# A change to a kernel

A Trainium2 kernel in raw Bass. Each change is traced through the code before it is run; then its result is given, and at the end why.

## The inputs

The reference program's inputs, by name, type and shape:

~~~text
x: float32 [32, 56, 128]
ctx_1024: float32 [32, 1500, 128]
L0_attn_w_qkv: float32 [128, 384]
L0_attn_proj_matrix: float32 [16, 8, 32]
L0_attn_w_out: float32 [128, 128]
L0_attn_b_out: float32 [128]
L0_xattn_Wq: float32 [128, 128]
L0_xattn_bq: float32 [128]
L0_xattn_Wk: float32 [128, 128]
L0_xattn_bk: float32 [128]
L0_xattn_Wv: float32 [128, 128]
L0_xattn_bv: float32 [128]
L0_xattn_Wo: float32 [128, 128]
L0_xattn_bo: float32 [128]
L0_ffn_W1: float32 [128, 512]
L0_ffn_b1: float32 [512]
L0_ffn_quantum_phases: float32 [512]
L0_ffn_quantum_weights_real: float32 [512]
L0_ffn_quantum_weights_imag: float32 [512]
L0_ffn_W2: float32 [512, 128]
L0_ffn_b2: float32 [128]
~~~

## The kernel

This version passes the check below. Parts that the changes do not touch are left out, as marked.

~~~python
from contextlib import ExitStack
import numpy as np
import concourse.bass as bass
from concourse import mybir
F32 = mybir.dt.float32
F16 = mybir.dt.float16
ALU = mybir.AluOpType
ACT = mybir.ActivationFunctionType
AX = mybir.AxisListType
P = 128
B, N, D = 32, 56, 128
S = 1500
# ... lines 13 to 15 left out
SLOT = 64
QUADS = B // 8
QT = 8 * SLOT
G = 4
GC = 4 * N
HQ = H * N
KP = 125
KT = S // KP
KC = 3
CH = S // KC
MB = HQ // P
NM = MB * KC
# ... lines 28 to 30 left out
RING = 3
KVW = 33
# ... lines 33 to 41 left out
_at = 0
for _name, _w in (("ident", P), ("wqT", P), ("wkT", P), ("wv", P), ("proj", H * FEAT), ("w_out", P),
                  ("WqT", P), ("bq", 1), ("maskKV", 32), ("rows", 3 * P),
                  ("WkT", P), ("WvT", P), ("WoT", P), ("WoSlots", 4 * P), ("selA", P),
                  ("selB", P), ("maskQ", 4), ("maskM", H), ("W1", FF), ("W2", FF),
                  ("bk", 1), ("bv", 1), ("b1", 4), ("theta", 4), ("wr", 4), ("wi", 4)):
    PACK[_name] = (_at, _w)
    _at += _w
PACKW = _at
PACK_FIRST = PACK["WkT"][0]
def wait_past(engine, semaphore, count):
    if not isinstance(count, int) or count > 0:
# ... lines 54 to 83 stand in the diff
        def w(name):
            at, width = PACK[name]
            return pack[:, at:at + width]
        row_at = PACK["rows"][0]
        shared = {
            "pack": pack, "w": w, "ident": w("ident"), "wslots": w("WoSlots").rearrange("p (s n) -> p s n", s=4),
            "b_out_row": pack[0:1, row_at:row_at + P],
            "bo_row": pack[0:1, row_at + P:row_at + 2 * P],
            "b2_row": pack[0:1, row_at + 2 * P:row_at + 3 * P],
        }
        for name, shape in (("eps", [P, 1]), ("b2_all", [P, P]), ("x_all", [P, QUADS, 4 * D]),
                            ("u_bias", [P, 4]), ("s_coef", [P, 4])):
# ... lines 96 to 99 left out
def ln_stats(dve, src, stats, mv, sems, q):
    stats_done, var_ready, settled = sems
    for p in range(4):
        last = dve.bn_stats(stats[:, p, :], src[:, p * D:(p + 1) * D])
    last.then_inc(stats_done, 1)
    dve.wait_ge(stats_done, q + 1)
    settle(dve, settled)
    for p in range(4):
        last = dve.bn_aggr(mv[:, p, :], stats[:, p, :])
    last.then_inc(var_ready, 1)
def ln_apply(dve, src, dst, mv, std, rstd, std_ready, rstd_ready, q):
    dve.wait_ge(std_ready, q + 1)
    dve.reciprocal(rstd[:, :], std[:, :]).then_inc(rstd_ready, 1)
    dve.wait_ge(rstd_ready, q + 1)
    for p in range(4):
        last = dve.tensor_scalar(dst[:, p * D:(p + 1) * D], src[:, p * D:(p + 1) * D],
                                 mv[:, p, 0:1], rstd[:, p:p + 1], ALU.subtract, ALU.mult)
    return last
def decoder_block(nc, ctx_dram, x_dram, pack_dram, out_dram, m):
    pack, w, ident, eps, b2_all, wslots = (m[k] for k in ("pack", "w", "ident", "eps", "b2_all", "wslots"))
# ... lines 120 to 126 stand in the diff
            return stack.enter_context(nc.sbuf_tensor(name, shape, dt))
        def sem(name):
            return stack.enter_context(nc.semaphore(name))
        wqp, wkp = sb("wqp", [P, H * FEAT]), sb("wkp", [P, H * FEAT])
        WkH, WkL = sb("WkH", [P, P], F16), sb("WkL", [P, P], F16)
        WvH, WvL = sb("WvH", [P, P], F16), sb("WvL", [P, P], F16)
        ones = sb("ones", [P, P])
        eps_z = sb("eps_z", [P, 1])
        b_all = sb("b_all", [P, P])
        xq = sb("xq", [P, 4 * D])
        xres = sb("xres", [P, 4 * D])
        xT = sb("xT", [P, QT])
# ... lines 139 to 150 left out
        qh = sb("qh", [P, B * SLOT], F16)
        ql = sb("ql", [P, B * SLOT], F16)
        q_stack = sb("q_stack", [96, G, B * SLOT], F16)
# ... lines 154 to 175 left out
        YO = banks[7]
# ... lines 177 to 179 left out
        kh, kl = sb("kh", [P, S], F16), sb("kl", [P, S], F16)
# ... lines 181 to 185 left out
        mx = sb("mx", [P, NM])
# ... lines 187 to 189 left out
        o_sb = sb("o_sb", [P, 2, GC])
        r_sb = sb("r_sb", [P, 2, GC])
        o_n = sb("o_n", [P, 4, 2, SLOT])
        c_loaded, c_hi, c_split = [sem("c_loaded0"), sem("c_loaded1")], sem("c_hi"), sem("c_split")
        ready = {k: sem(f"unit_{k}") for k in "TKVMRY"}
# ... lines 195 to 199 left out
        o_copied, r_inv, o_ready, y_added = sem("o_copied"), sem("r_inv"), sem("o_ready"), sem("y_added")
# ... lines 201 to 210 left out
                                                  for what in ("stats", "var", "std", "rstd"))
        x2_done, x2T_ps, x2T_sb, x2b_done, h_ps = (sem("x2_done"), sem("x2T_ps"), sem("x2T_sb"), sem("x2b_done"),
                                                   sem("h_ps"))
        turns_ready, whole_ready, frac_ready, sine_ready = (sem("turns_ready"), sem("whole_ready"),
                                                            sem("frac_ready"), sem("sine_ready"))
        z_ready, hid_ready, f_ps, y_done, out_ready, stored = (sem("z_ready"), sem("hid_ready"), sem("f_ps"),
                                                               sem("y_done"), sem("out_ready"), sem("stored"))
        UNITS = QUADS * G
        LAST = QUADS - 1
        W1, W2 = w("W1"), w("W2").rearrange("p (g n) -> p g n", g=G)
        out_view = out_dram.rearrange("(q p e) n d -> q e n p d", q=QUADS, e=2)
        X2T_BANK, F_BANK = banks[4], banks[5]
# ... lines 223 to 229 stand in the diff
            def _(sp):
                sp.dma_start(pack[:, 0:PACK_FIRST], pack_dram[:, 0:PACK_FIRST]).then_inc(pack_first, 16)
                sp.wait_ge(x_zeroed, 1)
                for e in range(2):
                    sp.dma_start(x_pairs[SLOT * e:SLOT * e + N, 0:4, :], x_view[e, :, 0:4, :]
                                 ).then_inc(x_first, 16)
                sp.dma_start(pack[:, PACK_FIRST:], pack_dram[:, PACK_FIRST:]).then_inc(pack_rest, 16)
                for e in range(2):
                    sp.dma_start(x_pairs[SLOT * e:SLOT * e + N, 4:, :], x_view[e, :, 4:, :]
                                 ).then_inc(x_rest, 16)
                def load(n, buf):
# ... lines 241 to 244 left out
                def stack_q(q):
# ... lines 246 to 250 left out
                    for c, part in enumerate((qh, ql, qh)):
# ... lines 252 to 257 left out
                def stack_k(n, u):
                    sp.wait_ge(kl_done, (n + 1) * KC)
                    settle(sp, sp_settled)
                    for c, part in enumerate((kh, kh, kl)):
# ... lines 262 to 277 left out
                def body(b, u, stage2, load4):
                    if load4:
                        sp.wait_ge(c_split, b + 3)
                        settle(sp, sp_settled)
                        load(b + 4, u)
                    if stage2:
                        wait_past(sp, s_ready, b * KT)
                        settle(sp, sp_settled)
                        stack_k(b + 1, 1 - u)
                        place_m(b + 1, 1 - u)
                for b in range(2):
                    body(b, b, True, True)
                with sp.Fori(1, (B - 4) // 2) as i:
                    for u in range(2):
                        body(i * 2 + u, u, True, True)
                for b in range(B - 4, B):
                    body(b, b % 2, b + 1 < B, b + 4 < B)
                for q in range(QUADS):
                    sp.wait_ge(out_ready, q + 1)
                    for e in range(2):
                        sp.dma_start(out_view[q, e, :, :, :],
                                     x_all[SLOT * e:SLOT * e + N, q, :].rearrange("r (p d) -> r p d", p=4)
# ... lines 300 to 302 left out
            def _(pool):
# ... lines 304 to 333 left out
                def split(n, buf, half):
                    pool.wait_ge(c_loaded[buf], half * 16 + 16)
# ... lines 336 to 341 left out
                def diag_q(n, u):
                    q = q_stack[0:96, :, bass.ds(n * SLOT, N)].rearrange("p g (o n) -> p g o n", o=1)
                    nc.gpsimd.tensor_tensor(
                        q_diag[u][0:96, :].rearrange("p (g h n) -> p g h n", g=G, h=4),
                        q.to_broadcast([96, G, 4, N]),
                        w("maskQ")[0:96, :].rearrange("p (o h e) -> p o h e", o=1, e=1).to_broadcast([96, G, 4, N]),
                        ALU.mult).then_inc(qd_ready, 1)
                def max_q(n, u):
                    q = qh[:, bass.ds(n * SLOT, N)].rearrange("p (o n) -> p o n", o=1)
                    nc.gpsimd.tensor_tensor(
                        q_max[u][:, :].rearrange("p (h n) -> p h n", h=H), q.to_broadcast([P, H, N]),
                        w("maskM").rearrange("p (h o) -> p h o", o=1).to_broadcast([P, H, N]),
                        ALU.mult).then_inc(qm_ready, 1)
# ... lines 355 to 366 left out
                pool.wait_ge(ready["T"], 3)
                split(1, 1, 0)
                pool.wait_ge(ready["T"], 6)
                split(2, 0, 1)
                pool.wait_ge(q_stacked, 192 * QUADS)
                def body(b, pair, u, s1, s2, s3):
                    if s2:
                        wait_past(pool, s_ready, b * KT)
                        settle(pool, pool_settled)
                        diag_q(b + 1, 1 - u)
                    if s1:
                        pool.wait_ge(ready["M"], (b + 1) * NM)
                        settle(pool, pool_settled)
                        max_q(b + 2, u)
                    if s3:
                        pool.wait_ge(ready["T"], b * 3 + 9)
                        split(b + 3, 1 - u, pair + 1 + u)
                for b in range(2):
                    body(b, 0, b, True, True, True)
                with pool.Fori(1, (B - 4) // 2) as i:
                    for u in range(2):
                        body(i * 2 + u, i, u, True, True, True)
                for b in range(B - 4, B):
                    body(b, b // 2, b % 2, b + 2 < B, b + 1 < B, b + 3 < B)
# ... lines 391 to 404 left out
            def _(act):
                for i, dst in enumerate((wqp, wkp)):
# ... lines 407 to 409 left out
                def front(q, back):
# ... lines 411 to 424 left out
                    nc.scalar.activation(den[:, :], banks[3], ACT.Identity, bias=eps_z[:, 0:1]).then_inc(den_done, 1)
# ... lines 426 to 430 left out
                    nc.scalar.copy(x1T[:, :], banks[0]).then_inc(x1T_sb, 1)
                def q_hi(q):
                    act.wait_ge(q_ps, q + 1)
                    nc.scalar.activation(qh[:, bass.ds(q * QT, QT)], banks[1], ACT.Identity,
                                         bias=w("bq")).then_inc(qh_done, 1)
                def exp(b, t):
                    act.wait_ge(s_ready, b * KT + t + 1)
                    wait_past(act, pv_done, b * KT + t - PBUF + 1)
                    nc.scalar.activation(probs[0:KP, t % PBUF, :].rearrange("p (a c) -> p a c", a=2),
                                         scores[t % 2][0:KP, :, 0:2 * GC], ACT.Exp, scale=SCALE).then_inc(p_ready, 1)
                def v_copy(n, i, u, bank):
# ... lines 442 to 453 stand in the diff
                    front(q, True)
                act.wait_ge(init, INIT)
# ... lines 456 to 469 stand in the diff
                        for kind, i in plans[u][t]:
                            if kind == "V" and s2:
                                v_copy(b + 1, i, 1 - u, ring[slots[u][kind, i]])
                        if not s2:
                            if t == ROOT_STEP:
                                root_f(0, 0, 4 * LAST, 1)
                            if t in X2T_STEPS:
# ... lines 477 to 483 stand in the diff
                                         bias=eps[:, 0:1]).then_inc(ln_std[k], 1)
                def x2_T(q):
                    act.wait_ge(x2T_ps, q + 1)
                    nc.scalar.copy(x2T[:, q, :], X2T_BANK).then_inc(x2T_sb, 1)
                for b in range(2):
                    body(b, b % 2, True, True)
                with act.Fori(1, B // 2 - 1) as i:
                    for u in range(2):
                        body(i * 2 + u, u, True, True)
                for b in range(B - 2, B):
                    body(b, b % 2, b + 2 < B, b + 1 < B)
                def turn(k):
                    act.wait_ge(h_ps, k + 1)
                    wait_past(act, frac_ready, k - 1)
                    nc.scalar.activation(turns[:, k % 2, :], banks[k % G], ACT.Identity,
# ... lines 499 to 526 left out
            def _(pe):
                pe.wait_ge(pack_first, 16)
                for i, name in enumerate(("wqT", "wkT")):
# ... lines 530 to 536 left out
                def x_T(q):
                    pe.wait_ge(xq_ready, q + 1)
                    for p in range(4):
                        last = nc.tensor.transpose(banks[0][:, p * P:(p + 1) * P], xq[:, p * D:(p + 1) * D], ident)
                    last.then_inc(xT_ps, 1)
                def values(q):
                    pe.wait_ge(xT_sb, q + 1)
                    wait_past(pe, aT_done, q)
                    for p in range(4):
                        last = nc.tensor.matmul(banks[1][:, p * P:(p + 1) * P], xT[:, p * P:(p + 1) * P], w("wv"),
                                                start=True, stop=True)
                    last.then_inc(v_ps, 1)
# ... lines 549 to 558 left out
                def key_values(q):
                    pe.wait_ge(v_sb, q + 1)
                    wait_past(pe, xr_done, q)
                    for i in range(2):
                        pe.wait_ge(feat_done, q * 8 + 2 * i + 2)
                        wait_past(pe, kv_sb, q * 2 + i)
                        for p in (2 * i, 2 * i + 1):
                            for e in range(2):
                                rows = slice(SLOT * e, SLOT * e + N)
                                for g in range(G):
                                    at = (4 * (p % 2) + g) * KVW
                                    last = nc.tensor.matmul(banks[6 + e][:, at:at + KVW], kf[rows, p, g * P:(g + 1) * P],
                                                            v_s[rows, p * G + g, :], start=True, stop=True)
                        last.then_inc(kv_ps, 1)
                def attend(q):
                    pe.wait_ge(feat_done, q * 8 + 8)
                    pe.wait_ge(kv_sb, q * 2 + 2)
                    for p in range(4):
                        for e in range(2):
                            tok = slice(p * P + SLOT * e, p * P + SLOT * e + SLOT)
                            for bank, sums in ((banks[2], kvn), (banks[3], kvd)):
                                for g in range(G):
                                    last = nc.tensor.matmul(bank[32 * g:32 * g + 32, tok],
                                                            sums[:, p // 2, e, 4 * (p % 2) + g, :], qf[:, g, tok],
                                                            start=True, stop=True)
                    last.then_inc(at_ps, 1)
                def out_projection(q):
                    pe.wait_ge(aT_done, q + 1)
                    wait_past(pe, kv_sb, q * 2 + 2)
                    for p in range(4):
                        last = nc.tensor.matmul(YO[:, p * P:(p + 1) * P], aT[:, p * P:(p + 1) * P], w("w_out"),
                                                start=True, stop=True)
                    last.then_inc(yo_ps, 1)
                def x1_T(q):
                    pe.wait_ge(x1_done, q + 1)
                    for p in range(4):
                        last = nc.tensor.transpose(banks[0][:, p * P:(p + 1) * P], x1[:, p * D:(p + 1) * D], ident)
                    last.then_inc(x1T_ps, 1)
# ... lines 597 to 617 left out
                def unit(kind, i, n, u, slot, before):
                    if before is not None:
                        held, j, k = before
                        pe.wait_ge(DONE[held], k * PER[held] + j + 1)
                    bank = ring[slot]
                    if kind == "T":
                        if i == 0:
                            pe.wait_ge(c_split, n + 1)
                        out = bank.bitcast(F16).rearrange("p (t k) -> p t k", t=TPB)
                        for j in range(TPB):
                            last = nc.tensor.transpose(out[:, j, :], c_hl[:, i * TPB + j, :], ident16[:, :])
                    elif kind == "K":
                        if i == 0:
                            pe.wait_ge(cT_done, n * 3 + 3)
                        for k, (wt, part) in enumerate(((WkH, 0), (WkH, KT), (WkL, 0))):
                            last = nc.tensor.matmul(bank[:, 0:CH], wt[:, :],
                                                    cT[:, part + 4 * i:part + 4 * i + 4, 0:KP],
                                                    start=(k == 0), stop=(k == 2))
                    elif kind == "V":
                        for j in range(4):
                            for k, (part, wt) in enumerate(((0, WvH), (KT, WvH), (0, WvL))):
                                last = nc.tensor.matmul(bank[:, j * P:(j + 1) * P], cT[:, part + 4 * i + j, :],
                                                        wt[:, :], start=(k == 0), stop=(k == 2))
                    elif kind == "M":
                        r, c = divmod(i, KC)
                        if i == 0:
                            pe.wait_ge(kh_done, n * KC + KC)
                            pe.wait_ge(qm_ready, n + 1)
# ... lines 646 to 660 stand in the diff
                    last.then_inc(ready[kind], 1)
                def score(b, t, u):
                    if t == 0:
                        pe.wait_ge(k_stacked, (b + 1) * 16 * 12)
                        pe.wait_ge(qd_ready, b + 1)
                        pe.wait_ge(m_placed, (b + 1) * 64)
                    wait_past(pe, p_ready, b * KT + t - 1)
                    for g in range(G):
                        last = nc.tensor.matmul(scores[t % 2][:, g // 2, (g % 2) * GC:(g % 2 + 1) * GC],
                                                k_stack[u][0:ROWS, g, t * KP:t * KP + P],
                                                q_diag[u][0:ROWS, g * GC:(g + 1) * GC], start=True, stop=True)
                    last.then_inc(s_ready, 1)
                def pv(b, t, u):
                    if t == 0:
                        pe.wait_ge(v_done, b * 3 + 3)
                        wait_past(pe, o_copied, b)
                    pe.wait_ge(p_ready, b * KT + t + 1)
                    for j in range(G):
                        at = j * GC
                        nc.tensor.matmul(O[32 * j:32 * j + 32, 0:3 * N], v_ext[u][0:KP, t, j, 0:32],
                                         probs[0:KP, t % PBUF, at:at + 3 * N], start=(t == 0), stop=(t == KT - 1),
                                         skip_group_check=True)
                    for j in range(G):
                        at = j * GC
                        last = nc.tensor.matmul(O[32 * j:32 * j + 16, 3 * N:GC], v_ext[u][0:KP, t, j, 32:48],
# ... lines 686 to 697 stand in the diff
                    for t in range(KT):
# ... lines 699 to 708 stand in the diff
                    go("K", 2)
                def x2_T(q):
                    pe.wait_ge(x2_done, q + 1)
                    wait_past(pe, x2T_sb, q)
                    for p in range(4):
                        last = nc.tensor.transpose(X2T_BANK[:, p * P:(p + 1) * P], x_all[:, q, p * D:(p + 1) * D],
                                                   ident)
                    last.then_inc(x2T_ps, 1)
                def hidden(q):
                    pe.wait_ge(x2T_sb, q + 1)
                    for g in range(G):
                        wait_past(pe, z_ready, (q - 1) * G + g + 1)
                        nc.tensor.matmul(banks[g], W1[:, g * P:(g + 1) * P], x2T[:, q, :], start=True,
                                         stop=True).then_inc(h_ps, 1)
                def project(q):
                    pe.wait_ge(hid_ready, (q + 1) * G)
                    wait_past(pe, y_done, q)
                    for p in range(4):
                        for g in range(G):
                            last = nc.tensor.matmul(F_BANK[:, p * P:(p + 1) * P], hid[q % 2][:, g, p * P:(p + 1) * P],
                                                    W2[:, g, :], start=(g == 0), stop=(g == G - 1))
                    last.then_inc(f_ps, 1)
                def prologue(kind, count, n, held):
                    for i in range(count):
                        unit(kind, i, n, n % 2, i % RING, held[i % RING])
                        held[i % RING] = (kind, i, n)
# ... lines 735 to 737 left out
                held = [None] * RING
                prologue("T", 3, 0, held)
                out_projection(QUADS - 1)
                prologue("K", 3, 0, held)
                x1_T(QUADS - 1)
                prologue("V", 3, 0, held)
                queries(QUADS - 1)
                prologue("M", NM, 0, held)
                prologue("T", 3, 1, held)
                prologue("K", 3, 1, held)
                pe.wait_ge(ql_done, QUADS)
                nc.tensor.matmul(banks[1][0:1, 0:P], w("bv"), w("WoT"), start=True, stop=True).then_inc(row_ps, 1)
# ... lines 750 to 767 stand in the diff
                x2_T(LAST)
                project(1)
                hidden(LAST)
                project(2)
                project(LAST)
            @block.vector
            def _(dve):
                dve.memset(c_hl[96:P, :, :], 0.0).then_inc(init, 1)
                dve.wait_ge(row_ps, 1)
                dve.tensor_copy(b_all[:, :], banks[4][:, 0:P]).then_inc(row_done, 1)
                dve.tensor_copy(b2_all[:, :], banks[4][:, P:2 * P]).then_inc(row_done, 1)
# ... lines 779 to 801 left out
                def key_values(q):
                    for i in range(2):
                        dve.wait_ge(kv_ps, q * 2 + i + 1)
                        src = psum[:, 6:8, 0:8 * KVW].rearrange("p e (a c) -> p e a c", a=8)
                        dve.tensor_tensor(kvn[:, i, :, :, :], src[:, :, :, 0:32], mask_kv, ALU.mult)
                        dve.tensor_tensor(kvd[:, i, :, :, :], src[:, :, :, 32:33].to_broadcast([P, 2, 8, 32]), mask_kv,
                                          ALU.mult).then_inc(kv_sb, 1)
# ... lines 809 to 812 left out
                def attend(q):
                    dve.wait_ge(den_done, q + 1)
                    dve.reciprocal(rden[:, :], den[:, :]).then_inc(rden_done, 1)
                    dve.wait_ge(rden_done, q + 1)
                    dve.tensor_tensor(aT[:, :], banks[2], rden[:, :], ALU.mult).then_inc(aT_done, 1)
# ... lines 818 to 835 left out
                for name, hi, lo in (("WkT", WkH, WkL), ("WvT", WvH, WvL)):
                    dve.tensor_tensor(lo[:, :], w(name), hi[:, :], ALU.subtract).then_inc(split_done, 1)
# ... lines 838 to 840 left out
                dve.memset(o_n[:, :, :, :], 0.0).then_inc(init, 1)
                steps = [0]
                def chain(ins):
                    ins.then_inc(c_step, 1)
                    steps[0] += 1
                    dve.wait_ge(c_step, steps[0])
                theta = w("theta")
                n, f0, f1, sn, cs = (ang[:, i, :] for i in range(5))
                chain(dve.tensor_scalar(n, theta, INV2PI, None, ALU.mult))
                chain(dve.tensor_scalar(n, n, ROUND, -ROUND, ALU.add, ALU.add))
                chain(dve.scalar_tensor_tensor(theta_r[:, :], n, -C1, theta, ALU.mult, ALU.add))
                chain(dve.scalar_tensor_tensor(theta_r[:, :], n, -C2, theta_r[:, :], ALU.mult, ALU.add))
                chain(dve.scalar_tensor_tensor(theta_r[:, :], n, -C3, theta_r[:, :], ALU.mult, ALU.add))
                chain(dve.tensor_scalar(f0, theta_r[:, :], INV2PI, None, ALU.mult))
                chain(dve.scalar_tensor_tensor(u_bias[:, :], w("b1"), 0.1 * INV2PI, f0, ALU.mult, ALU.add))
                chain(dve.tensor_scalar(f0, f0, 0.5, -0.5, ALU.min, ALU.max))
                chain(dve.tensor_scalar(f1, f0, 0.25, None, ALU.add))
                chain(dve.tensor_scalar(n, f1, ROUND, -ROUND, ALU.add, ALU.add))
                dve.tensor_tensor(f1, f1, n, ALU.subtract).then_inc(turns_in, 1)
                front(1, True)
                with dve.Fori(2, QUADS) as q:
                    front(q, True)
                def t_copy(n, i, bank):
                    dve.wait_ge(ready["T"], n * 3 + i + 1)
                    if i == 0:
                        wait_past(dve, ready["V"], n * 3)
# ... lines 867 to 877 stand in the diff
                    if i == 0:
                        wait_past(dve, m_fold, n)
                    dve.tensor_reduce(mx[:, i:i + 1], bank[:, 0:CH], AX.X, ALU.max).then_inc(mx_done, 1)
                def m_row(n):
                    dve.wait_ge(mx_done, (n + 1) * NM)
                    dve.tensor_reduce(mrow[:, :], mx[:, :].rearrange("p (r c) -> p r c", c=KC), AX.X,
                                      ALU.max).then_inc(m_fold, 1)
                    dve.wait_ge(m_fold, n + 1)
                    dve.tensor_scalar(m16[:, 0:MB], mrow[:, :], -1.0 / SHIFT, None, ALU.mult).then_inc(m_cast, 1)
# ... lines 887 to 919 stand in the diff
                for i in range(NM):
                    m_max(0, i, ring[i % RING])
                m_row(0)
# ... lines 923 to 929 stand in the diff
                chain(dve.tensor_tensor(ang[:, 5, :], ang[:, 5, :], ang[:, 6, :], ALU.add))
# ... lines 931 to 937 stand in the diff
                                bank = ring[slots[u][kind, i]]
                            if kind == "M" and s2:
                                m_max(b + 1, i, bank)
                                if i == NM - 1:
# ... lines 942 to 964 stand in the diff
                    last.then_inc(ln_stats_done[k], 1)
                def variances(k, pairs, count):
                    dve.wait_ge(ln_stats_done[k], count)
                    for a in pairs:
                        last = dve.bn_aggr(mv_f[:, k, a, :], stats_f[:, a, :])
                    last.then_inc(ln_var[k], 1)
                def invert_std(k, pairs, count):
                    dve.wait_ge(ln_std[k], count)
                    dve.reciprocal(rstd_f[:, k, pairs[0]:pairs[-1] + 1], std_f[:, k, pairs[0]:pairs[-1] + 1]
                                   ).then_inc(ln_rstd[k], 1)
                    dve.wait_ge(ln_rstd[k], count)
                def normalised(k, q):
                    for a in range(4 * q, 4 * q + 4):
                        last = dve.tensor_scalar(x_pairs[:, a, :], x_pairs[:, a, :], mv_f[:, k, a, 0:1],
                                                 rstd_f[:, k, a:a + 1], ALU.subtract, ALU.mult)
                    return last
                body(B - 2, B // 2 - 1, 0, False, True, True)
                early = range(4 * LAST)
                dve.wait_ge(y_added, 4 * LAST)
                stats_of(0, early)
                variances(0, early, 1)
# ... lines 986 to 992 stand in the diff
                    dve.tensor_scalar(whole[:, k % 2, :], turns[:, k % 2, :], ROUND, -ROUND, ALU.add,
                                      ALU.add).then_inc(whole_ready, 1)
                def modulated(k):
                    dve.wait_ge(sine_ready, k + 1)
                    wait_past(dve, hid_ready, k - 1)
                    dve.scalar_tensor_tensor(z[:, k % 2, :], sine[:, k % 2, :], s_coef[:, k % G:k % G + 1],
                                             banks[k % G], ALU.mult, ALU.add).then_inc(z_ready, 1)
                def sum3(q):
                    dve.wait_ge(f_ps, q + 1)
                    dve.wait_ge(x2b_done, q + 1)
                    dve.tensor_tensor(x_all[:, q, :], F_BANK, x_all[:, q, :], ALU.add).then_inc(y_done, 1)
                    dve.wait_ge(y_done, q + 1)
                    pairs = range(4 * q, 4 * q + 4)
                    stats_of(1, pairs)
                    variances(1, pairs, q + 1)
# ... lines 1008 to 1022 stand in the diff
                        variances(0, last_quad, 2)
                    if k == ROOT_UNIT:
                        invert_std(0, last_quad, 2)
                        normalised(0, LAST).then_inc(x2_done, 1)
                    if k >= G and k % G == 3:
                        sum3(k // G - 1)
                invert_std(1, early, 1)
                for q in range(LAST):
                    normalised(1, q).then_inc(out_ready, 1)
                sum3(LAST)
                invert_std(1, last_quad, 2)
                normalised(1, LAST).then_inc(out_ready, 1)
def pack_inputs(i):
# ... lines 1036 to 1040 left out
    t["wqT"][:], t["wkT"][:], t["wv"][:] = wqkv[:, 0:D].T, wqkv[:, D:2 * D].T, wqkv[:, 2 * D:]
# ... lines 1042 to 1044 left out
    for name in ("Wq", "Wk", "Wv", "Wo"):
        t[name + "T"][:] = f["L0_xattn_" + name].T
    for h in range(H):
        j, s = divmod(h, 4)
        at = 32 * j + (8 + 8 * s if s < 3 else 0)
        t["WoSlots"][at:at + HD, s * P:(s + 1) * P] = f["L0_xattn_Wo"].T[h * HD:(h + 1) * HD]
    t["selA"][32 * (part // 32), part] = 1
    t["selB"][32 * (part // 32) + 8, part] = 1
# ... lines 1053 to 1060 left out
    for name, key in (("bq", "L0_xattn_bq"), ("bk", "L0_xattn_bk"), ("bv", "L0_xattn_bv")):
        t[name][:, 0] = f[key]
    for name, key in (("b1", "L0_ffn_b1"), ("theta", "L0_ffn_quantum_phases"),
                      ("wr", "L0_ffn_quantum_weights_real"), ("wi", "L0_ffn_quantum_weights_imag")):
        t[name][:] = f[key].reshape(4, P).T
    for n, key in enumerate(("L0_attn_b_out", "L0_xattn_bo", "L0_ffn_b2")):
        t["rows"][0, n * P:(n + 1) * P] = f[key]
    return np.ascontiguousarray(np.concatenate([t[name] for name in PACK], axis=1))
def kernel(**inputs):
# ... lines 1070 to 1074 left out
    drams = [nc.dram_tensor(name, a.shape, F32, kind="ExternalInput").ap() for name, a in arrays.items()]
    out = nc.dram_tensor("out", (B, N, D), F32, kind="ExternalOutput").ap()
    build(nc, *drams, out)
    return run_bass_kernel_spmd(nc, [arrays], core_ids=[0]).results[0]["out"]
~~~

## The check

Each version is built for the chip and then run in the instruction-level simulator with its race detector on. The run must end, and the outputs must be finite and agree with the reference within bounds. A version can fail by a data race, a semaphore race, a deadlock, NaN or inf, wrong values, a read of memory that it has not written, or a refusal by the build. The simulator fills memory that was never written with NaN and refuses most reads of bytes that still belong to an earlier tile.

## Change 1, to the kernel above

~~~diff
--- before.py
+++ after.py
@@ -54,30 +54,32 @@
         engine.wait_ge(semaphore, count)
 def settle(engine, counter):
     engine.nop().then_inc(counter, 1)
-END_SLOTS = {("R", 0): 2, ("R", 1): 1, ("Y", 0): 2}
+END_SLOT = 2
 ROOT_STEP = 4
 X2T_STEPS = (7, 9)
 ROOT_UNIT = 6
+M_COUNTS = (2, 2, 3, 2, 2, 3, 2, 2, 3)
+V_STEPS, T_STEPS, Y_STEP = (0, 2, 4), (8, 9, 10), 3
 TAIL = [("K", c) for c in range(KC)]
 def unit_plan(u):
     steps = [[] for _ in range(KT)]
     m = 0
-    for t, count in enumerate((2, 1, 2, 2, 2, 3, 3, 3, 3) if u == 0 else (3, 2, 2, 3, 2, 2, 3, 2, 2)):
+    for t, count in enumerate(M_COUNTS, start=1):
         for _ in range(count):
             steps[t].append(("M", m))
             m += 1
+    for i, t in enumerate(V_STEPS):
+        steps[t].append(("V", i))
+    for i, t in enumerate(T_STEPS):
+        steps[t].append(("T", i))
+    steps[0].insert(0, ("R", 0))
     if u == 0:
-        steps[1] = [("R", 0), ("R", 1)] + steps[1]
-        steps[3] = [("Y", 0)] + steps[3]
-    for c, t in enumerate((4, 6, 8) if u == 0 else (3, 5, 7)):
-        steps[t].append(("V", c))
-    steps[9] += [("T", 0), ("T", 1)]
-    steps[10] += [("T", 2)]
+        steps[Y_STEP].insert(0, ("Y", 0))
     return steps
-def ring_slots(u):
-    order = [unit for step in unit_plan(u) for unit in step] + TAIL
-    assert len(order) % RING == 0
-    return {unit: k % RING for k, unit in enumerate(order)}
+def ring_slots():
+    rounds = [[unit for step in unit_plan(u) for unit in step] + TAIL for u in range(2)]
+    assert (len(rounds[0]) + len(rounds[1])) % RING == 0
+    return [{unit: (k + u * len(rounds[0])) % RING for k, unit in enumerate(rounds[u])} for u in range(2)]
 def build(nc, ctx_dram, x_dram, pack_dram, out_dram):
     with ExitStack() as stack:
         pack = stack.enter_context(nc.sbuf_tensor("pack", [P, PACKW], F32))
@@ -120,7 +122,7 @@
     x_all, psum, banks, u_bias, s_coef = (m[k] for k in ("x_all", "psum", "banks", "u_bias", "s_coef"))
     x_pairs = x_all[:, :, :].rearrange("p q (a d) -> p (q a) d", a=4)
     TPB = 8
-    slots = [ring_slots(0), ring_slots(1)]
+    slots = ring_slots()
     plans = [unit_plan(0), unit_plan(1)]
     with ExitStack() as stack:
         def sb(name, shape, dt=F32):
@@ -223,7 +225,7 @@
         scores = [psum[:, 0:2, :], psum[:, 2:4, :]]
         ring = banks[4:7]
         O = banks[7]
-        PER = {"T": 3, "K": 3, "V": 3, "M": NM, "R": 2, "Y": 1}
+        PER = {"T": 3, "K": 3, "V": 3, "M": NM, "R": 1, "Y": 1}
         DONE = {"T": cT_done, "K": kl_done, "V": v_done, "M": mx_done, "R": r_inv, "Y": y_added}
         with nc.Block() as block:
             @block.sync
@@ -442,12 +444,12 @@
                     act.wait_ge(ready["V"], n * 3 + i + 1)
                     nc.scalar.copy(v_ext[u][0:KP, 4 * i:4 * i + 4, :, 8:40],
                                    bank[0:KP, :].rearrange("p (t j c) -> p t j c", t=4, j=G)).then_inc(v_done, 1)
-                def k_hi(n, i):
+                def k_hi(n, i, bank):
                     act.wait_ge(ready["K"], n * 3 + i + 1)
                     if i == 0:
                         wait_past(act, ready["M"], n * NM)
                         wait_past(act, k_stacked, n * 192)
-                    nc.scalar.activation(kh[:, i * CH:(i + 1) * CH], ring[i][:, 0:CH], ACT.Identity,
+                    nc.scalar.activation(kh[:, i * CH:(i + 1) * CH], bank[:, 0:CH], ACT.Identity,
                                          bias=w("bk")).then_inc(kh_done, 1)
                 front(0, False)
                 with act.Fori(1, QUADS) as q:
@@ -456,14 +458,14 @@
                 root(QUADS - 1)
                 x1_T(QUADS - 1)
                 for i in range(3):
-                    k_hi(0, i)
+                    k_hi(0, i, ring[i])
                 q_hi(QUADS - 1)
                 act.wait_ge(turns_in, 1)
                 nc.scalar.activation(ang[:, 3:5, :], ang[:, 1:3, :], ACT.Sin, scale=TWO_PI_BELOW).then_inc(sin_done, 1)
                 for i in range(3):
                     v_copy(0, i, 0, ring[i])
                 for i in range(3):
-                    k_hi(1, i)
+                    k_hi(1, i, ring[i])
                 def body(b, u, s1, s2):
                     for t in range(KT):
                         exp(b, t)
@@ -477,7 +479,7 @@
                                 x2_T(X2T_STEPS.index(t))
                     if s1:
                         for i in range(3):
-                            k_hi(b + 2, i)
+                            k_hi(b + 2, i, ring[slots[u]["K", i]])
                 def root_f(k, lo, hi, count):
                     act.wait_ge(ln_var[k], count)
                     nc.scalar.activation(std_f[:, k, lo:hi], mv_f[:, k, lo:hi, 1], ACT.Sqrt,
@@ -646,15 +648,12 @@
                         last = nc.tensor.matmul(bank[:, 0:CH], q_max[u][:, r * P:(r + 1) * P],
                                                 kh[:, c * CH:(c + 1) * CH], start=True, stop=True)
                     elif kind == "R":
-                        if i == 0:
-                            pe.wait_ge(o_copied, n * 2 + 2)
-                            last = nc.tensor.matmul(bank[:, 0:6 * N], w("selA"), o_sb[:, :, 0:3 * N], start=True,
-                                                    stop=True)
-                        else:
-                            last = nc.tensor.matmul(bank[:, 0:2 * N], w("selB"), o_sb[:, :, 3 * N:GC], start=True,
-                                                    stop=True)
+                        pe.wait_ge(o_copied, n + 1)
+                        nc.tensor.matmul(bank[:, 0:3 * N], w("selA"), o_sb[:, u, 0:3 * N], start=True, stop=True)
+                        last = nc.tensor.matmul(bank[:, 3 * N:GC], w("selB"), o_sb[:, u, 3 * N:GC], start=True,
+                                                stop=True)
                     else:
-                        pe.wait_ge(o_ready, n + 1)
+                        pe.wait_ge(o_ready, n * 2 + 2)
                         for s in range(4):
                             last = nc.tensor.matmul(bank[:, 0:D], o_n[:, s, :, :].rearrange("p e n -> p (e n)"),
                                                     wslots[:, s, :], start=(s == 0), stop=(s == 3))
@@ -686,12 +685,13 @@
                                                 probs[0:KP, t % PBUF, at + 3 * N:at + GC], start=False,
                                                 stop=(t == KT - 1), skip_group_check=True)
                     last.then_inc(pv_done, 1)
-                def body(b, pair, u, s1, s2, epilogue):
-                    held = [("K", c, b + 1) for c in range(KC)]
+                def body(b, pair, u, s1, s2, before):
+                    held = [None] * RING
+                    for c in range(KC):
+                        held[slots[1 - u]["K", c]] = ("K", c, b + 1)
                     def go(kind, i):
-                        n = {"T": b + 2, "K": b + 2, "R": pair - 1, "Y": pair - 1}.get(kind, b + 1)
-                        wanted = {"T": s1, "K": s1, "R": epilogue, "Y": epilogue}.get(kind, s2)
-                        if wanted:
+                        n = {"T": b + 2, "K": b + 2, "R": b - 1, "Y": pair - 1}.get(kind, b + 1)
+                        if {"T": s1, "K": s1, "R": before, "Y": before}.get(kind, s2):
                             slot = slots[u][kind, i]
                             unit(kind, i, n, u if kind in "TK" else 1 - u, slot, held[slot])
                             held[slot] = (kind, i, n)
@@ -699,10 +699,13 @@
                         score(b, t, u)
                         if not s2 and t in X2T_STEPS:
                             x2_T(X2T_STEPS.index(t))
-                        for kind, i in plans[u][t]:
+                        half = (len(plans[u][t]) + 1) // 2
+                        for kind, i in plans[u][t][:half]:
                             go(kind, i)
                         if t:
                             pv(b, t - 1, u)
+                        for kind, i in plans[u][t][half:]:
+                            go(kind, i)
                     go("K", 0)
                     pv(b, KT - 1, u)
                     go("K", 1)
@@ -750,18 +753,17 @@
                 pe.wait_ge(row_done, 3)
                 pe.wait_ge(o_zeroed, 1)
                 for b in range(2):
-                    body(b, 0, b % 2, True, True, False)
+                    body(b, 0, b % 2, True, True, b > 0)
                 with pe.Fori(1, B // 2 - 1) as i:
                     for u in range(2):
-                        body(i * 2 + u, i, u, True, True, u == 0)
+                        body(i * 2 + u, i, u, True, True, True)
                 for b in range(B - 2, B):
-                    body(b, b // 2, b % 2, b + 2 < B, b + 1 < B, b % 2 == 0)
+                    body(b, b // 2, b % 2, b + 2 < B, b + 1 < B, True)
                 pe.wait_ge(p_ready, B * KT)
                 hidden(0)
-                for i in range(2):
-                    unit("R", i, B // 2 - 1, 0, END_SLOTS["R", i], None)
+                unit("R", 0, B - 1, 1, END_SLOT, None)
                 x2_T(LAST - 1)
-                unit("Y", 0, B // 2 - 1, 0, END_SLOTS["Y", 0], None)
+                unit("Y", 0, B // 2 - 1, 0, END_SLOT, None)
                 hidden(1)
                 project(0)
                 hidden(2)
@@ -867,11 +869,11 @@
                         wait_past(dve, ready["K"], n * 3)
                     dve.tensor_copy(cT[:, i * TPB:(i + 1) * TPB, :],
                                     bank.bitcast(F16).rearrange("p (t k) -> p t k", t=TPB)).then_inc(cT_done, 1)
-                def k_lo(n, i):
+                def k_lo(n, i, bank):
                     dve.wait_ge(kh_done, n * 3 + i + 1)
                     if i == 0:
                         wait_past(dve, k_stacked, n * 192)
-                    dve.scalar_tensor_tensor(kl[:, i * CH:(i + 1) * CH], ring[i][:, 0:CH], w("bk"),
+                    dve.scalar_tensor_tensor(kl[:, i * CH:(i + 1) * CH], bank[:, 0:CH], w("bk"),
                                              kh[:, i * CH:(i + 1) * CH], ALU.add, ALU.subtract).then_inc(kl_done, 1)
                 def m_max(n, i, bank):
                     dve.wait_ge(ready["M"], n * NM + i + 1)
@@ -887,33 +889,26 @@
                     dve.wait_ge(m_cast, n + 1)
                     wait_past(dve, m_placed, n * 64)
                     dve.transpose(mT[:, :], m16[:, :]).then_inc(m_ready, 1)
-                def invert(pair, i, bank):
-                    dve.wait_ge(ready["R"], pair * 2 + i + 1)
-                    lo, n = (0, 3 * N) if i == 0 else (3 * N, N)
-                    dve.reciprocal(r_sb[:, :, lo:lo + n], bank[:, 0:2 * n].rearrange("p (e n) -> p e n", e=2)
-                                   ).then_inc(r_inv, 1)
-                def scale_o(pair):
-                    dve.wait_ge(r_inv, pair * 2 + 2)
-                    dve.tensor_tensor(o_n[:, :, :, 0:N].rearrange("p s e n -> p e s n"),
-                                      o_sb[:, :, :].rearrange("p e (s n) -> p e s n", s=4),
-                                      r_sb[:, :, :].rearrange("p e (s n) -> p e s n", s=4),
-                                      ALU.mult).then_inc(o_ready, 1)
+                def invert(b, u, bank):
+                    dve.wait_ge(ready["R"], b + 1)
+                    dve.reciprocal(r_sb[:, u, :], bank[:, 0:GC]).then_inc(r_inv, 1)
+                def scale_o(b, u):
+                    dve.wait_ge(r_inv, b + 1)
+                    dve.tensor_tensor(o_n[:, :, u, 0:N], o_sb[:, u, :].rearrange("p (s n) -> p s n", s=4),
+                                      r_sb[:, u, :].rearrange("p (s n) -> p s n", s=4), ALU.mult).then_inc(o_ready, 1)
                 def add_y(pair, bank):
                     dve.wait_ge(ready["Y"], pair + 1)
                     xs = x_pairs[:, bass.ds(pair, 1), :].rearrange("p o d -> p (o d)")
                     dve.tensor_tensor(xs, bank[:, 0:D], xs, ALU.add).then_inc(y_added, 1)
-                def o_copy(b, pair, u):
+                def o_copy(b, u):
                     dve.wait_ge(pv_done, b * KT + KT)
-                    if u == 0:
-                        wait_past(dve, ready["R"], pair * 2)
-                        wait_past(dve, o_ready, pair)
                     dve.tensor_copy(o_sb[:, u, :], O[:, 0:GC]).then_inc(o_copied, 1)
                 for i in range(3):
                     t_copy(0, i, ring[i])
                 residual(QUADS - 1)
                 normalise(QUADS - 1)
                 for i in range(3):
-                    k_lo(0, i)
+                    k_lo(0, i, ring[i])
                 dve.wait_ge(xr_done, QUADS)
                 dve.memset(O, 0.0).then_inc(o_zeroed, 1)
                 q_lo(QUADS - 1)
@@ -923,7 +918,7 @@
                 for i in range(3):
                     t_copy(1, i, ring[i])
                 for i in range(3):
-                    k_lo(1, i)
+                    k_lo(1, i, ring[i])
                 dve.wait_ge(sin_done, 1)
                 chain(dve.tensor_tensor(ang[:, 5, :], cs, w("wr"), ALU.mult))
                 chain(dve.tensor_tensor(ang[:, 6, :], sn, w("wi"), ALU.mult))
@@ -931,7 +926,7 @@
                 chain(dve.scalar_tensor_tensor(s_coef[:, :], ang[:, 5, :], 0.1, w("wi"), ALU.mult, ALU.mult))
                 dve.wait_ge(row_ps, 2)
                 dve.tensor_tensor(wslots[0:1, 0, :], banks[1][0:1, 0:P], m["bo_row"], ALU.add).then_inc(row_done, 1)
-                def body(b, pair, u, s1, s2, epilogue):
+                def body(b, pair, u, s1, s2, before):
                     for t in range(KT):
                         for kind, i in plans[u][t]:
                             if kind in "MTRY":
@@ -942,23 +937,21 @@
                                     m_row(b + 1)
                             if kind == "T" and s1:
                                 t_copy(b + 2, i, bank)
-                            if kind == "R" and epilogue:
-                                invert(pair - 1, i, bank)
-                                if i == 1:
-                                    scale_o(pair - 1)
-                            if kind == "Y" and epilogue:
+                            if kind == "R" and before:
+                                invert(b - 1, 1 - u, bank)
+                                scale_o(b - 1, 1 - u)
+                            if kind == "Y" and before:
                                 add_y(pair - 1, bank)
-                    if s1:
-                        k_lo(b + 2, 0)
-                    o_copy(b, pair, u)
-                    if s1:
-                        k_lo(b + 2, 1)
-                        k_lo(b + 2, 2)
+                    for i in range(KC):
+                        if s1:
+                            k_lo(b + 2, i, ring[slots[u]["K", i]])
+                        if i == 0:
+                            o_copy(b, u)
                 for b in range(2):
-                    body(b, 0, b, True, True, False)
+                    body(b, 0, b, True, True, b > 0)
                 with dve.Fori(1, B // 2 - 1) as i:
                     for u in range(2):
-                        body(i * 2 + u, i, u, True, True, u == 0)
+                        body(i * 2 + u, i, u, True, True, True)
                 def stats_of(k, pairs):
                     for a in pairs:
                         last = dve.bn_stats(stats_f[:, a, :], x_pairs[:, a, :])
@@ -986,7 +979,7 @@
                 invert_std(0, early, 1)
                 for q in range(LAST):
                     normalised(0, q).then_inc(x2_done, 1)
-                body(B - 1, B // 2 - 1, 1, False, False, False)
+                body(B - 1, B // 2 - 1, 1, False, False, True)
                 def rounded(k):
                     dve.wait_ge(turns_ready, k + 1)
                     wait_past(dve, frac_ready, k - 1)
@@ -1008,15 +1001,14 @@
                 last_pair, last_quad = B // 2 - 1, range(4 * LAST, 4 * QUADS)
                 rounded(0)
                 rounded(1)
-                for i in range(2):
-                    invert(last_pair, i, ring[END_SLOTS["R", i]])
-                scale_o(last_pair)
+                invert(B - 1, 1, ring[END_SLOT])
+                scale_o(B - 1, 1)
                 for k in range(UNITS):
                     modulated(k)
                     if k + 2 < UNITS:
                         rounded(k + 2)
                     if k == 0:
-                        add_y(last_pair, ring[END_SLOTS["Y", 0]])
+                        add_y(last_pair, ring[END_SLOT])
                     if k == 1:
                         dve.wait_ge(y_added, last_pair + 1)
                         stats_of(0, last_quad)
~~~

### Trace

1. Hunks in order.
 - Plan constants and `unit_plan`: one R per item at step 0 for both parities, Y at step 3 for u=0, M over steps 1-9, V at 0/2/4, T at 8/9/10. `ring_slots` numbers slots across both parities. Ring = banks 4-6.
 - `PER["R"]` goes from 2 to 1.
 - ACT: `k_hi` takes its bank as an argument, from `slots[u]["K", i]` in the loop.
 - PE `unit`: R reads `o_sb[:, u, :]` and waits `o_copied`; Y waits `o_ready` at `n * 2 + 2`.
 - PE `body`: `held` is built from `slots[1 - u]`; R runs whenever `before`; units are split around `pv`.
 - PE calls: `before` is `b > 0`, then True, including both tail bodies; one final R in `END_SLOT`.
 - DVE: `k_lo` bank argument, per-item `invert`/`scale_o`, `o_copy` without its two waits, and calls to match.

2. Plan counts. `M_COUNTS` sums to 2+2+3+2+2+3+2+2+3 = 21. WoSlots indexes heads through `divmod(h, 4)` with four j, which fits H = 16. Then HQ = 16*56 = 896, MB = 7 and NM = 21, so they agree. Round 0 has 1 R + 3 V + 1 Y + 21 M + 3 T = 29, then 3 K, so 32. Round 1 has 31. 32+31 = 63, a multiple of 3, and the assertion holds.

3. Slots. Round 0: R is k=0, slot 0; K0, K1, K2 are k=29, 30, 31, slots 2, 0, 1. Round 1 is shifted by 32: R is slot 2, and K0-K2 are 60, 61, 62, slots 0, 1, 2. At b=0, `held` comes from `slots[1]["K", c]`, 0, 1, 2, which matches the prologue's `i % RING` for K of item 1. ACT and DVE use `ring[slots[u]["K", i]]` for item b+2, the bank PE writes. The bank bookkeeping closes.

4. Does R at step 0 of b=1 stall the start? PE does `pe.wait_ge(o_copied, n + 1)` with n=0, so 1. Near its end DVE body 0 runs `k_lo(2, 0)`, then `o_copy(0, 0)`. `k_lo` needs `kh_done`, which needs the K0 unit, issued before `pv(0, 10)`. `o_copy` needs `pv_done` 11, and that `pv` sits before `go("K", 1)`. PE can issue all of these before body 1, so there is no cycle. DVE body 1 meets R first and runs `invert(0, 0, bank)` on slot 2, the slot PE used.

5. Removed waits of `o_copy`. Body b=2 overwrites `o_sb[:, 0, :]`, read by R of item 0. DVE waited `ready["R"]` at 1 inside `invert(0, ...)` in body 1, earlier in its own stream, so that matmul is complete. `scale_o(0, 0)` also read those bytes; it is on DVE, and in body 2, before the copy, `m_row(3)` waits for `mx_done`, which later DVE instructions raise, so that read is complete. Closed.

6. `o_n` halves. Y of pair 0 runs in body 2, step 3, waiting `o_ready` 2. `scale_o(0)` and `scale_o(1)` have run by step 0 of body 2, giving 2. The next write of half 0 is `scale_o(2, 0)` in body 3, after `add_y(0)` waited `ready["Y"]` 1. Ordered both ways.

7. R's two matmuls: columns 0:168 and 168:224, one bank, both `start=True`. The Trainium skill's "PSUM — Partial Sum Buffer" says that flag clears written bits over the bank, not data. Neither result is accumulated onto later, so both values survive.

8. V moved to step 0: can `v_copy(b+1, 0, 1-u)` overwrite `v_ext[1-u]` while `pv(b-1, 10)` reads it? ACT waits `ready["V"]` at (b+1)*3+1, attached to a matmul issued after that `pv`. The skill's "TensorE: Matmul & The Clock Gate" says matmuls start and complete in program order. Closed.

9. T at steps 8-10: `t_copy(b+2, 0)` overwrites cT after `wait_past(dve, ready["V"], n * 3)` with n=b+2, so V of item b+1 is finished; V2 is at step 4. `K` then waits `cT_done`. Closed.

10. Middle trip, b=16, u=0: `held` has K of item 17 at slots 0, 1, 2. R is slot 0 and waits `kl_done` >= 17*3+0+1 = 52. Items 0-17 give up to 54, since K of item 17 was made in body 15. Met.

11. Tail, b=30: s1 is `32 < 32`, False, s2 True, `before` True. `held` names item 31, so R waits 31*3+1 = 94. K of item 31 was made in body 29, with n = b+2. Met. With s1 False, `go("K", c)` does nothing, and DVE's `if s1:` skips `k_lo(32, ...)`.

12. Tail, b=31, u=1: `held[slots[0]["K", c]] = ("K", c, b + 1)` now names item 32: slot 2 holds ("K", 0, 32). Is this entry consumed? Previously no unit was wanted in this body (s1, s2 and the epilogue flag all False). Now the call passes True, so `{"T": s1, "K": s1, "R": before, "Y": before}` selects R at step 0. R's slot is 2, and `unit("R", 0, 30, 0, 2, ("K", 0, 32))` runs.

13. That unit first does `pe.wait_ge(DONE[held], k * PER[held] + j + 1)`: `kl_done` >= 32*3+0+1 = 97. The printed `kl_done` increments are one per `k_lo`: items 0 and 1 outside the bodies, items 2-31 from bodies 0-29, for 32*3 = 96. `stack_k`'s wait at `(n + 1) * KC` confirms three per item. No printed line supplies a 97th.

14. Who stalls: PE has issued `score(31, 0)` and stops before R. ACT can finish `exp(31, 0)` but waits for `s_ready` of step 1. DVE either waits for `ln_std` of the early quads, which ACT raises at step 4 of this body, or for `ready["R"]` 31. Neither can raise `kl_done`. The stall is permanent.

15. Banks in this tail: `x2_T` uses bank 4, while R and the final R/Y use bank 6 (`END_SLOT` = 2). No overlap precedes the stall.

16. Weighing: the ordering questions on `o_sb`, `o_n`, `v_ext` and the ring all close on named waits. One fault is certain on every schedule: PE waits for 97 on a semaphore that ends at 96, for a K unit of item 32 that does not exist. The forecast is that the run reaches the last item and hangs there.

Verdict before the run: it deadlocks (chance of passing: 3 in 100).

### Result

The version deadlocked.

~~~text
DeadlockException: Deadlock detected!
simulate(): machine quiescent with 20 timeline(s) still parked — deadlock:
  core 0 I-1194: parked on SemWait { wait: SyncWait { sync_type: semaphore, id: 170, ant_name: Some("s_ready"), wait_mode: sem_ge_imm, wait_value: Some(374), wait_reg: None }, receive_overhead_ns: 4 }
  core 0 I-3553: parked on SemWait { wait: SyncWait { sync_type: semaphore, id: 160, ant_name: Some("kl_done"), wait_mode: sem_ge_imm, wait_value: Some(97), wait_reg: None }, receive_overhead_ns: 12 }
  core 0 I-427: parked on SemWait { wait: SyncWait { sync_type: semaphore, id: 200, ant_name: Some("out_ready"), wait_mode: sem_ge_imm, wait_value: Some(1), wait_reg: None }, receive_overhead_ns: 0 }
  core 0 I-4735: parked on SemWait { wait: SyncWait { sync_type: semaphore, id: 183, ant_name: Some("ln2_std"), wait_mode: sem_ge_imm, wait_value: Some(1), wait_reg: None }, receive_overhead_ns: 7 }
[cut]
~~~

## Trying a fix

Steps 12 and 13 found this fault: the message's I-3553 parked on `kl_done` at 97 is R's wait on the nonexistent `("K", 0, 32)`. With `s2` False, `held` must instead name slot 2's last real user, M 20 of item 31.

~~~diff
--- before.py
+++ after.py
@@ -688,6 +688,9 @@
                 def body(b, pair, u, s1, s2, before):
                     held = [None] * RING
-                    for c in range(KC):
-                        held[slots[1 - u]["K", c]] = ("K", c, b + 1)
+                    if s2:
+                        for c in range(KC):
+                            held[slots[1 - u]["K", c]] = ("K", c, b + 1)
+                    else:
+                        held[slots[1 - u]["M", NM - 1]] = ("M", NM - 1, b)
                     def go(kind, i):
                         n = {"T": b + 2, "K": b + 2, "R": b - 1, "Y": pair - 1}.get(kind, b + 1)
~~~

M 20 has k = 26 in round 0, so it used slot 2, where R of item 30 goes. The new wait is `mx_done` at 31*21+20+1 = 672, exactly what 32 items supply, all before DVE leaves body 30. The final R waits `o_copied` at 32, behind `invert(30)`, so bank 6 stays ordered. The tail beyond this stall has never run and may hide another fault, but its R, Y and `o_ready` counts close at 32, 16 and 32. Chance of passing: 89 in 100.

The patched version passed the check.

The patched version passed in the simulator, race detector included, and was not run on a chip, so 672 is reached and the tail beyond the stall ends with values within bounds. The patch cures the fault: R of item 30 now waits for a unit that exists. No part of the change is given up. The new wait adds no order. R of item 30 also waits for `o_copied` at 31, and DVE makes that count in `o_copy(30, 0)`, after `m_row(31)` has waited for `mx_done` at 672. The try's "must instead name" is therefore too strict: by the printed waits, an empty holder entry would have kept bank 6 ordered too.

## Why change 1 failed

The deciding rule comes from the code: a wait above the total of all increments never ends. A chip would hang too; this is the Trainium skill's unsatisfiable semaphore wait ("Debugging Trainium Hangs").

The passing kernel wrote the same kind of entry for an item past the last, but its last body had `epilogue` False as well as `s1` and `s2`, so no unit read it.

The trace in hindsight. The forecast was right. Steps 12 and 13 decided it. Step 14 named the ACT wait and, as one of two options, the DVE wait that the message prints.

Step 4 is false in "`pv_done` 11": KT is 1500/125 = 12, so `o_copy(0, 0)` waits for 12. Its "issued before `pv(0, 10)`" names the wrong call: K0 stands directly before `pv(0, 11)`. Step 8 is incomplete: `pv(b-1, 10)` does read `v_ext[1-u]`, but the last reader is `pv(b-1, 11)`, which also stands before the V unit. Neither point changes the closing argument of its step.

Step 2 inferred H = 16, whose definition is left out. The patched version keeps the plan, slots and removed waits, so the doubts of steps 3 to 11 are settled for the simulator only.

To carry over. When a change makes a unit run in a last iteration that used to run none, evaluate the ring's holder entries for that iteration and compare each resulting wait with the semaphore's final total. A holder named as item `b + 1` does not exist when b is the last item.
